# A change to a kernel

A Trainium2 kernel in Tile for eight cores. Each change is traced through the code before it is run; then its result is given, and at the end why.

## The inputs

From the reference program:

~~~python
kernel_name = 'mk_seq_preln_d1_jaxref_r4_71c0b6'
~~~

The reference program's inputs, by name, type and shape, before any split over the cores:

~~~text
L0_attn_X: bfloat16 [8, 512, 256]
L0_attn_Wq: bfloat16 [256, 1024]
L0_attn_Wk: bfloat16 [256, 256]
L0_attn_Wv: bfloat16 [256, 256]
L0_attn_Wo: bfloat16 [1024, 256]
L0_ffn_ln1_g: bfloat16 [256]
L0_ffn_ln1_b: bfloat16 [256]
L0_ffn_w1: bfloat16 [1024, 256]
L0_ffn_b1: bfloat16 [1024]
L0_ffn_ln2_g: bfloat16 [1024]
L0_ffn_ln2_b: bfloat16 [1024]
L0_ffn_w2: bfloat16 [256, 1024]
L0_ffn_b2: bfloat16 [256]
~~~

## The kernel

This version passes the check below.

~~~python
from contextlib import ExitStack
import ml_dtypes
import numpy as np
import concourse.bass as bass
from concourse import mybir
from concourse.libnrt import PhysicalAddress, get_dma_mask_from_physical, logical_to_physical_core_id
BF = mybir.dt.bfloat16
F32 = mybir.dt.float32
ALU = mybir.AluOpType
ACT = mybir.ActivationFunctionType
AX = mybir.AxisListType
ET = mybir.EngineType
NT = 7
QW = 55
KW = 122
EPS = 1e-5
BIG = 1e30
def input_shard_spec():
    return {"L0_attn_X": (("core_a", "core_b", "hbm"), None, None)}
def bcast(ap, dims):
    return bass.AP(tensor=ap.tensor, offset=ap.offset, ap=[ap.ap[0]] + dims)
def kernel(tc, ins, outs):
    nc = tc.nc
    x = ins["L0_attn_X"]
    out = outs[0]
    q = np.arange(64)[:, None]
    k = np.arange(128)[None, :]
    ok0 = k <= q
    ok1 = (k <= q + 64) & ((k < 4) | (k >= q + 1))
    j = k - 4
    ok2 = (j < 0) | ((q <= j) & (j <= q + 63))
    ml = np.stack([np.where(o, 0.0, -BIG) for o in (ok0, ok1, ok2)], 1)
    ml = np.concatenate([ml, ml], 0).astype(ml_dtypes.bfloat16)
    qq = np.arange(512)[:, None]
    kk_ = np.arange(512)[None, :]
    mf = np.where((kk_ <= qq) & ((kk_ < 4) | (kk_ >= qq - 63)), 0.0, -3e38).astype(ml_dtypes.bfloat16)
    ident_d = nc.inline_tensor(np.eye(128).astype(ml_dtypes.bfloat16), name="ident_c")
    ml_d = nc.inline_tensor(ml.reshape(128, 384), name="maskl_c")
    mf_d = nc.inline_tensor(mf, name="maskf_c")
    with (
        tc.sbuf_pool(name="const", bufs=1) as cp,
        tc.sbuf_pool(name="work", bufs=2) as wp,
        tc.psum_pool(name="psum", bufs=1) as pp,
        ExitStack() as es,
    ):
        xt = cp.tile([128, 4, 256], BF, name="xt")
        xv = x[0].rearrange("(i p) d -> p i d", p=128)
        nc.sync.dma_start(out=xt[:, 0:2, :], in_=xv[:, 0:2, :])
        nc.scalar.dma_start(out=xt[:, 2:4, :], in_=xv[:, 2:4, :])
        ident = cp.tile([128, 128], BF, name="ident")
        nc.scalar.dma_start(out=ident[:], in_=ident_d[:, :])
        wk = cp.tile([128, 2, 256], BF, name="wk")
        wv = cp.tile([128, 2, 256], BF, name="wv")
        wq = cp.tile([128, 2, 1024], BF, name="wq")
        nc.scalar.dma_start(out=wk[:], in_=ins["L0_attn_Wk"].rearrange("(k p) n -> p k n", p=128))
        wqv = ins["L0_attn_Wq"].rearrange("(k p) (cc half c d) -> k cc half p c d", p=128, cc=2, half=2, c=4)
        wqd = wq[:].rearrange("p k (cc c half d) -> k cc half p c d", cc=2, half=2, c=4)
        for cc in range(2):
            for half in range(2):
                for kk in range(2):
                    nc.sync.dma_start(out=wqd[kk, cc, half], in_=wqv[kk, cc, half])
        nc.scalar.dma_start(out=wv[:], in_=ins["L0_attn_Wv"].rearrange("(k p) n -> p k n", p=128))
        maskl = cp.tile([128, 3, 128], BF, name="maskl")
        nc.sync.dma_start(out=maskl[:].rearrange("p a b -> p (a b)"), in_=ml_d[:, :])
        pid = nc.gpsimd.partition_id()
        own = cp.tile([128, 512], BF, name="own")
        og = cp.tile([128, 1], BF, name="og")
        nc.gpsimd.dma_start(out=own[:, 0:256], in_=ins["L0_ffn_w1"][bass.ds(pid * 128, 128), :])
        nc.gpsimd.dma_start(
            out=own[:, 256:512].rearrange("p (c h) -> p c h", c=2),
            in_=ins["L0_ffn_w2"].rearrange("(c p) h -> p c h", p=128)[:, :, bass.ds(pid * 128, 128)],
        )
        vecs = cp.tile([32, 128], BF, name="vecs")
        nc.vector.memset(vecs[:], 0.0)
        for name, r0, n in (
            ("ln1_g", 0, 2),
            ("ln1_b", 2, 2),
            ("b1", 4, 8),
            ("ln2_g", 12, 8),
            ("ln2_b", 20, 8),
        ):
            nc.sync.dma_start(
                out=vecs[r0 : r0 + n, :],
                in_=ins["L0_ffn_" + name].rearrange("(n p) -> n p", p=128),
            )
        b2row = cp.tile([1, 256], BF, name="b2row")
        nc.sync.dma_start(out=b2row[:], in_=ins["L0_ffn_b2"].rearrange("(o n) -> o n", o=1))
        wo = cp.tile([128, 8, 256], BF, name="wo")
        wov = ins["L0_attn_Wo"].rearrange("(cc half c d) n -> cc half d c n", cc=2, half=2, c=4, d=64)
        for cc in range(2):
            for half in range(2):
                nc.sync.dma_start(
                    out=wo[half * 64 : half * 64 + 64, cc * 4 : cc * 4 + 4, :], in_=wov[cc, half]
                )
        maskf = cp.tile([128, 4, 512], BF, name="maskf")
        nc.sync.dma_start(out=maskf[:], in_=mf_d.rearrange("(i p) n -> p i n", p=128))
        ones = cp.tile([128, 128], BF, name="ones")
        nc.vector.memset(ones[:], 1.0)
        ones32 = cp.tile([128, 128], F32, name="ones32")
        nc.vector.memset(ones32[:], 1.0)
        mhalf = cp.tile([128, 2], F32, name="mhalf")
        nc.vector.memset(mhalf[:], -0.5)
        xT = cp.tile([128, 2, 520], BF, name="xT")
        qT = cp.tile([128, 8, 520], BF, name="qT")
        kp = cp.tile([128, 2, 520], BF, name="kp")
        v = cp.tile([128, 8, 4, 65], BF, name="v")
        rall = cp.tile([128, 9, 2, 4], F32, name="rall")
        w2g = cp.tile([128, 8, 256], BF, name="w2g")
        for t in (xT[:, :, 512:520], qT[:, :, 512:520], kp[:, :, 512:520]):
            nc.vector.memset(t, 0.0)
        for t in (v[:, :, :, 64:65], rall[:]):
            nc.vector.memset(t, 1.0)
        def warm(n):
            wt = pp.tile([128, 512], F32, name="warm", tag="s", bufs=2)
            for i in range(n):
                nc.tensor.matmul(
                    wt[:], lhsT=ones[:], rhs=bcast(ones[:, 0:1], [[0, 4], [1, 128]]), start=True, stop=True
                )
        wall = cp.tile([128, 8, 768], BF, name="wall")
        mineW = cp.tile([128, 768], BF, name="mineW")
        aall = cp.tile([128, 8, 2], F32, name="aall")
        every = [cp.tile([128, 8, 256], BF, name="every%d" % i) for i in range(4)]
        mine = [cp.tile([128, 256], BF, name="mine%d" % i) for i in range(4)]
        cl = es.enter_context(
            tc.collective(
                replica_groups=[list(range(8))],
                shared_outs=[aall[:], wall[:]] + [e[:] for e in every],
                sems=6,
            )
        )
        st4 = cp.tile([128, 4, 6], F32, name="st4")
        mv4 = cp.tile([128, 4, 2], F32, name="mv4")
        rs4 = cp.tile([128, 4], F32, name="rs4")
        xn = cp.tile([128, 4, 256], BF, name="xn")
        def norm1_stats():
            for i in range(2):
                nc.vector.bn_stats(out=st4[:, i, :], in_=xt[:, i, :])
            for i in range(4):
                nc.vector.bn_aggr(out=mv4[:, i, :], in_=st4[:, i, :])
                if i < 2:
                    nc.vector.bn_stats(out=st4[:, i + 2, :], in_=xt[:, i + 2, :])
                if i % 2 == 1:
                    rs = rs4[:, i - 1 : i + 1]
                    nc.vector.tensor_scalar(
                        out=rs, in0=mv4[:, i - 1 : i + 1, 1], scalar1=EPS, scalar2=None, op0=ALU.add
                    )
                    nc.gpsimd.tensor_tensor(out=rs, in0=rs, in1=mhalf[:], op=ALU.pow)
        def norm1(h):
            pT = pp.tile([128, 2, 256], BF, name="pT", tag="s", bufs=2)
            for e in range(2):
                i = 2 * h + e
                nc.vector.tensor_scalar(
                    out=xn[:, i, :],
                    in0=xt[:, i, :],
                    scalar1=mv4[:, i, 0:1],
                    scalar2=rs4[:, i : i + 1],
                    op0=ALU.subtract,
                    op1=ALU.mult,
                )
                for c in range(2):
                    nc.tensor.transpose(
                        pT[:, c, e * 128 : e * 128 + 128], xn[:, i, c * 128 : c * 128 + 128], ident[:]
                    )
            dst = xT[:, :, h * 256 : h * 256 + 256]
            if h == 0:
                nc.scalar.copy(out=dst, in_=pT[:])
            else:
                nc.vector.tensor_copy(out=dst, in_=pT[:])
        def queries(h, c):
            pq = pp.tile([128, 2, 256], F32, name="pq", tag="o" if h == 0 and c < 4 else "y", bufs=2)
            for e in range(2):
                for kk in range(2):
                    nc.tensor.matmul(
                        pq[:, e, :],
                        lhsT=wq[:, kk, (c + e) * 128 : (c + e) * 128 + 128],
                        rhs=xT[:, kk, h * 256 : h * 256 + 256],
                        start=kk == 0,
                        stop=kk == 1,
                    )
            dst = qT[:, c : c + 2, h * 256 : h * 256 + 256]
            if c % 4 == 0:
                nc.scalar.copy(out=dst, in_=pq[:])
            else:
                nc.vector.tensor_copy(out=dst, in_=pq[:])
        kA = cp.tile([128, 2, NT, KW], BF, name="kA")
        def keys():
            for cc in range(2):
                pk = pp.tile([128, 512], F32, name="pk", tag="s", bufs=2)
                for kk in range(2):
                    nc.tensor.matmul(
                        pk[:],
                        lhsT=wk[:, kk, cc * 128 : cc * 128 + 128],
                        rhs=xT[:, kk, 0:512],
                        start=kk == 0,
                        stop=kk == 1,
                    )
                if cc == 0:
                    nc.scalar.copy(out=kp[:, cc, 0:512], in_=pk[:])
                else:
                    nc.vector.tensor_copy(out=kp[:, cc, 0:512], in_=pk[:])
            for cc in range(2):
                nc.vector.tensor_copy(out=kA[:, cc, :, 0:4], in_=bcast(kp[:, cc, 0:4], [[0, NT], [1, 4]]))
                nc.vector.tensor_copy(
                    out=kA[:, cc, :, 4:KW], in_=bcast(kp[:, cc, 65:66], [[QW, NT], [1, 118]])
                )
        def vals(t2):
            pv = pp.tile([128, 2, 4, 64], F32, name="pv", tag="y" if t2 else "o", bufs=2)
            for e in range(2):
                t = t2 * 2 + e
                off, n = (0, 128) if t == 0 else (6 + t * QW, KW)
                for kk in range(2):
                    nc.tensor.matmul(
                        pv[0:n, e, :, :],
                        lhsT=xT[:, kk, off : off + n],
                        rhs=wv[:, kk, :],
                        start=kk == 0,
                        stop=kk == 1,
                    )
            if t2 == 0:
                nc.scalar.copy(out=v[:, 0, :, 0:64], in_=pv[:, 0, :, :])
                nc.scalar.copy(out=v[0:KW, 1, :, 0:64], in_=pv[0:KW, 1, :, :])
            else:
                nc.scalar.copy(out=v[0:KW, t2 * 2 : t2 * 2 + 2, :, 0:64], in_=pv[0:KW])
            t0 = max(t2 * 2, 1)
            n = t2 * 2 + 2 - t0
            nc.vector.tensor_copy(
                out=v[0:4, t0 : t0 + n, :, 0:64], in_=bcast(v[0:4, 0, :, 0:64], [[0, n], [65, 4], [1, 64]])
            )
        yT = cp.tile([128, 8, 520], BF, name="yT")
        units = [(0, 0, 64, 0, 64), (0, 1, 128, 64, 64)] + [(t, 2, KW, 73 + QW * t, QW) for t in range(1, 8)]
        def scores(ui):
            t, mi, nk, q0, nq = units[ui]
            ps = pp.tile([128, 2, 512], F32, name="ps_s", tag="s", bufs=2)
            for half in range(2):
                hs = slice(half * 64, half * 64 + nq)
                nc.tensor.matmul(
                    ps[0:nk, half, 0 : 8 * nq],
                    lhsT=maskl[hs, mi, 0:nk],
                    rhs=bcast(ident[hs, half * 64 : half * 64 + 1], [[0, 8], [1, nq]]),
                    start=True,
                    stop=False,
                )
            for cc in range(2):
                for half in range(2):
                    hs = slice(half * 64, half * 64 + 64)
                    nc.tensor.matmul(
                        ps[0:nk, half, cc * 4 * nq : (cc + 1) * 4 * nq],
                        lhsT=kp[hs, cc, 0:nk] if t == 0 else kA[hs, cc, t - 1, :],
                        rhs=qT[hs, cc * 4 : cc * 4 + 4, q0 : q0 + nq],
                        start=False,
                        stop=cc == 1,
                    )
            p = wp.tile([128, 2, 512], BF, name="p", bufs=3)
            nc.scalar.activation(
                out=p[0:nk, :, 0 : 8 * nq], in_=ps[0:nk, :, 0 : 8 * nq], func=ACT.Exp, scale=0.125
            )
            return p
        yns = {}
        def values(ui, pm):
            t, mi, nk, q0, nq = units[ui]
            yn = wp.tile([128, 2, 2, 2, 64], BF, name="yn", bufs=4)
            yns[ui] = yn
            for cc in range(2):
                po = pp.tile([128, 2, 2, 65], F32, name="po", tag="o", bufs=2)
                for half in range(2):
                    for hp in range(2):
                        o = cc * 4 * nq + hp * 2 * nq
                        nc.tensor.matmul(
                            po[0 : 2 * nq, hp, half, :],
                            lhsT=pm[0:nk, half, o : o + 2 * nq],
                            rhs=v[0:nk, t, cc * 2 + half, :],
                            start=True,
                            stop=True,
                        )
                r = rall[0 : 2 * nq, ui, cc, :]
                nc.vector.reciprocal(
                    out=r.rearrange("p (a b) -> p a b", a=2), in_=po[0 : 2 * nq, :, :, 64]
                )
                nc.vector.tensor_tensor(
                    out=yn[0 : 2 * nq, cc].rearrange("p a b d -> p (a b) d"),
                    in0=po[0 : 2 * nq].rearrange("p a b d -> p (a b) d")[:, :, 0:64],
                    in1=bcast(r, [[1, 4], [0, 64]]),
                    op=ALU.mult,
                )
        def turn(ui):
            t, mi, nk, q0, nq = units[ui]
            yn = yns[ui]
            py = pp.tile([128, 8 * 64], BF, name="py", tag="y", bufs=2)
            for cc in range(2):
                for hp in range(2):
                    o = (cc * 4 + hp * 2) * nq
                    nc.tensor.transpose(
                        py[:, o : o + 2 * nq],
                        yn[0 : 2 * nq, cc, hp].rearrange("p b d -> p (b d)"),
                        ident[0 : 2 * nq, 0 : 2 * nq],
                    )
            dst = yT[:, :, q0 : q0 + nq]
            pv = py[:, 0 : 8 * nq].rearrange("p (c q) -> p c q", q=nq)
            if ui >= 7:
                nc.vector.tensor_copy(out=dst, in_=pv)
            else:
                nc.scalar.copy(out=dst, in_=pv)
        av = cp.tile([128, 2], F32, name="av")
        vc = cp.tile([128, 32], F32, name="vc")
        vcb = cp.tile([128, 32], BF, name="vcb")
        def ternary_sums():
            asum = cp.tile([128, 2], F32, name="asum")
            junk = cp.tile([128, 512], BF, name="junk")
            for i in range(2):
                fs = slice(i * 256, i * 256 + 256)
                nc.vector.scalar_tensor_tensor(
                    out=junk[:, fs],
                    in0=own[:, fs],
                    scalar=-1.0,
                    in1=own[:, fs],
                    op0=ALU.mult,
                    op1=ALU.max,
                    accum_out=asum[:, i : i + 1],
                )
            cl.remote_dma_broadcast_einops(
                aall[:], asum[:], remote_sem=cl.sems[4], repeat="R p f -> S p R f"
            )
            cl.wait_inc(cl.sems[4], 16, acquire=[aall[:]])
        def ternary_weights():
            pa = pp.tile([128, 8, 2], F32, name="pa", tag="y", bufs=2)
            nc.tensor.matmul(
                pa[:].rearrange("p r w -> p (r w)"),
                lhsT=ones32[:],
                rhs=aall[:].rearrange("p r w -> p (r w)"),
                start=True,
                stop=True,
            )
            thr = cp.tile([128, 4], F32, name="thr")
            nc.vector.tensor_reduce(
                out=av[:], in_=pa[:].rearrange("p r w -> p w r"), axis=AX.X, op=ALU.add
            )
            nc.vector.tensor_scalar(
                out=av[:], in0=av[:], scalar1=1.0 / 262144, scalar2=1e-5, op0=ALU.mult, op1=ALU.max
            )
            nc.vector.tensor_scalar(out=thr[:, 0:2], in0=av[:], scalar1=0.5, scalar2=None, op0=ALU.mult)
            nc.vector.tensor_scalar(out=thr[:, 2:4], in0=av[:], scalar1=-0.5, scalar2=None, op0=ALU.mult)
            lo = cp.tile([128, 512], BF, name="lo")
            hi = cp.tile([128, 512], BF, name="hi")
            hls.extend([lo, hi, thr])
        def ternary_split(i):
            lo, hi, thr = hls
            fs = slice(i * 256, i * 256 + 256)
            nc.gpsimd.tensor_scalar(
                out=lo[:, fs], in0=own[:, fs], scalar1=thr[:, 2 + i : 3 + i], scalar2=None, op0=ALU.is_lt
            )
            nc.gpsimd.tensor_scalar(
                out=hi[:, fs], in0=own[:, fs], scalar1=thr[:, i : i + 1], scalar2=None, op0=ALU.is_gt
            )
            nc.gpsimd.tensor_tensor(out=hi[:, fs], in0=hi[:, fs], in1=lo[:, fs], op=ALU.subtract)
        hls = []
        def ternary_send():
            hi = hls[1]
            pw = pp.tile([128, 512], BF, name="pw", tag="y", bufs=2)
            for c in range(4):
                nc.tensor.transpose(pw[:, c * 128 : c * 128 + 128], hi[:, c * 128 : c * 128 + 128], ident[:])
            nc.scalar.copy(out=mineW[:, 0:512], in_=pw[:])
            ogf = cp.tile([128, 1], F32, name="ogf")
            nc.vector.tensor_copy(out=ogf[:], in_=og[:])
            nc.vector.tensor_scalar(
                out=mineW[:, 512:768], in0=mineW[:, 256:512], scalar1=ogf[:], scalar2=None, op0=ALU.mult
            )
            cl.remote_dma_broadcast_einops(
                wall[:], mineW[:], remote_sem=cl.sems[5], repeat="R p f -> S p R f"
            )
            cl.wait_inc(cl.sems[5], 16, acquire=[wall[:]])
        bfull = cp.tile([128, 256], F32, name="bfull")
        gs = cp.tile([128, 256], F32, name="gs")
        def vectors():
            pvec = pp.tile([128, 32], BF, name="pvec", tag="y", bufs=2)
            nc.tensor.transpose(pvec[:], vecs[:], ident[0:32, 0:32])
            nc.vector.tensor_copy(out=vc[:], in_=pvec[:])
            nc.vector.tensor_copy(out=vcb[:], in_=vc[:])
        def rows():
            pgb = pp.tile([128, 2, 256], F32, name="pgb", tag="s", bufs=2)
            for w in range(2):
                for jj in range(8):
                    nc.tensor.matmul(
                        pgb[:, w, :],
                        lhsT=ones[:] if w == 0 else bcast(vcb[:, 20 + jj : 21 + jj], [[0, 128]]),
                        rhs=wall[:, jj, 512:768] if w == 0 else wall[:, jj, 256:512],
                        start=jj == 0,
                        stop=jj == 7,
                    )
            nc.scalar.activation(out=gs[:], in_=pgb[:, 0, :], func=ACT.Copy, scale=1.0 / 1024)
            nc.scalar.activation(out=bfull[:], in_=pgb[:, 1, :], func=ACT.Copy, scale=av[:, 1:2])
        def center(eng, jjs):
            for jj in jjs:
                eng.tensor_tensor(
                    out=w2g[:, jj, :], in0=wall[:, jj, 512:768], in1=gs[:], op=ALU.subtract
                )
        def rows2():
            pb2 = pp.tile([128, 256], F32, name="pb2", tag="s", bufs=2)
            nc.tensor.matmul(pb2[:], lhsT=ones[0:1, :], rhs=b2row[:], start=True, stop=True)
            nc.vector.tensor_tensor(out=bfull[:], in0=bfull[:], in1=pb2[:], op=ALU.add)
        yT4 = yT[:, :, 0:512].rearrange("p c (i q) -> p c i q", q=128)
        x2 = cp.tile([128, 4, 256], F32, name="x2")
        zz = cp.tile([128, 4, 256], BF, name="zz")
        hT = cp.tile([128, 2, 512], BF, name="hT")
        uT = cp.tile([128, 8, 4, 129], BF, name="uT")
        nc.vector.memset(uT[:, :, :, 128:129], 1.0)
        def project(i):
            po = pp.tile([128, 256], F32, name="pw_o", tag="y" if i in (0, 1) else "s", bufs=2)
            for c in range(8):
                nc.tensor.matmul(
                    po[:], lhsT=yT4[:, c, i, :], rhs=wo[:, c, :], start=c == 0, stop=c == 7
                )
            nc.vector.tensor_tensor(out=x2[:, i, :], in0=po[:], in1=xt[:, i, :], op=ALU.add)
            st = wp.tile([128, 6], F32, name="st", bufs=4)
            mv = wp.tile([128, 2], F32, name="mv", bufs=4)
            rs = wp.tile([128, 1], F32, name="rs", bufs=4)
            nc.vector.bn_stats(out=st[:], in_=x2[:, i, :])
            nc.vector.bn_aggr(out=mv[:], in_=st[:])
            nc.vector.tensor_scalar(
                out=rs[:], in0=mv[:, 1:2], scalar1=1.0 + EPS, scalar2=EPS * EPS, op0=ALU.mult, op1=ALU.add
            )
            nc.gpsimd.tensor_tensor(out=rs[:], in0=rs[:], in1=mhalf[:, 0:1], op=ALU.pow)
            mvs[i] = (mv, rs)
        mvs = {}
        def standard(i):
            mv, rs = mvs[i]
            nc.vector.tensor_scalar(
                out=zz[:, i, :], in0=x2[:, i, :], scalar1=mv[:, 0:1], scalar2=rs[:], op0=ALU.subtract, op1=ALU.mult
            )
        def addb(i):
            nc.gpsimd.tensor_tensor(out=x2[:, i, :], in0=x2[:, i, :], in1=bfull[:], op=ALU.add)
        def turn_hidden(i2):
            pz = pp.tile([128, 2, 256], BF, name="pz", tag="y", bufs=2)
            for e in range(2):
                i = i2 * 2 + e
                for c in range(2):
                    nc.tensor.transpose(
                        pz[:, c, e * 128 : e * 128 + 128], zz[:, i, c * 128 : c * 128 + 128], ident[:]
                    )
            ts = slice(i2 * 256, i2 * 256 + 256)
            for c in range(2):
                nc.vector.tensor_scalar(
                    out=hT[:, c, ts],
                    in0=pz[:, c, :],
                    scalar1=vc[:, c : c + 1],
                    scalar2=vc[:, 2 + c : 3 + c],
                    op0=ALU.mult,
                    op1=ALU.add,
                )
        def hidden(i2, j2s=range(4)):
            ts = slice(i2 * 256, i2 * 256 + 256)
            for j2 in j2s:
                for e in range(2):
                    jj = j2 * 2 + e
                    pu = pp.tile([128, 256], F32, name="pu", tag="oy"[jj % 2], bufs=2)
                    for c in range(2):
                        nc.tensor.matmul(
                            pu[:],
                            lhsT=wall[:, jj, c * 128 : c * 128 + 128],
                            rhs=hT[:, c, ts],
                            start=c == 0,
                            stop=c == 1,
                        )
                    nc.scalar.activation(
                        out=uT[:, jj, i2 * 2 : i2 * 2 + 2, 0:128],
                        in_=pu[:].rearrange("p (e q) -> p e q", e=2),
                        func=ACT.Gelu,
                        scale=av[:, 0:1],
                        bias=vc[:, 4 + jj : 5 + jj],
                    )
        def guard():
            ok = cp.tile([128, 72], F32, name="ok")
            cnt = cp.tile([128, 1], F32, name="cnt")
            rf = rall[:].rearrange("p a b c -> p (a b c)")
            nc.vector.tensor_scalar(out=ok[:], in0=rf, scalar1=1e-30, scalar2=None, op0=ALU.is_gt)
            nc.vector.scalar_tensor_tensor(
                out=ok[:], in0=rf, scalar=1e30, in1=ok[:], op0=ALU.is_lt, op1=ALU.mult, accum_out=cnt[:]
            )
            return cnt
        def verdict(cnt):
            bad = cp.tile([1, 1], mybir.dt.int32, name="bad")
            pc = pp.tile([1, 1], F32, name="pc", tag="s", bufs=2)
            nc.tensor.matmul(pc[:], lhsT=cnt[:], rhs=ones32[:, 0:1], start=True, stop=True)
            nc.vector.tensor_scalar(
                out=bad[:], in0=pc[:], scalar1=128 * 72 - 0.5, scalar2=None, op0=ALU.is_lt
            )
            return bad
        def redo(bad):
            flag = nc.values_load(
                bad[0:1, 0:1], engines=[ET.PE, ET.DVE, ET.Activation, ET.Pool, ET.SP], min_val=0, max_val=1
            )
            with tc.If(flag > 0):
                vp = cp.tile([128, 4, 2, 128], BF, name="vp")
                for t in range(4):
                    pv = pp.tile([128, 256], F32, name="pvf", tag="o", bufs=2)
                    for kk in range(2):
                        nc.tensor.matmul(
                            pv[:],
                            lhsT=xT[:, kk, t * 128 : t * 128 + 128],
                            rhs=wv[:, kk, :],
                            start=kk == 0,
                            stop=kk == 1,
                        )
                    nc.vector.tensor_copy(out=vp[:, t].rearrange("p a b -> p (a b)"), in_=pv[:])
                kf = cp.tile([128, 512], BF, name="kf")
                vf = cp.tile([128, 4, 128], BF, name="vf")
                with tc.For_i(0, 2) as cc:
                    nc.vector.tensor_copy(out=kf[:], in_=kp[:, bass.ds(cc, 1), 0:512])
                    nc.vector.tensor_copy(out=vf[:], in_=vp[:, :, bass.ds(cc, 1), :])
                    with tc.For_i(0, 4) as c4:
                        with tc.For_i(0, 4) as i:
                            exact(kf, vf, cc * 4 + c4, i)
                with tc.For_i(0, 4) as i:
                    project(bass.ds(i, 1))
                    standard(bass.ds(i, 1))
                addb(0)
                turn_hidden(0)
                hidden(0)
        def exact(kf, vf, c, i):
            qf = wp.tile([128, 128], BF, name="qf", bufs=2)
            qv = qT[:, :, 0:512].rearrange("p c (i q) -> p c i q", q=128)
            nc.vector.tensor_copy(out=qf[:], in_=qv[:, bass.ds(c, 1), bass.ds(i, 1), :])
            for half in range(2):
                hs = slice(half * 64, half * 64 + 64)
                ps = pp.tile([128, 512], F32, name="psf", tag="o", bufs=2)
                nc.tensor.matmul(ps[:], lhsT=qf[hs, :], rhs=kf[hs, :], start=True, stop=True)
                sm = wp.tile([128, 512], F32, name="smf", bufs=2)
                mx = wp.tile([128, 4], F32, name="mxf", bufs=2)
                pr = wp.tile([128, 512], BF, name="prf", bufs=2)
                pt = wp.tile([128, 4, 128], BF, name="ptf", bufs=2)
                nc.vector.tensor_tensor(out=sm[:], in0=ps[:], in1=maskf[:, bass.ds(i, 1), :], op=ALU.add)
                nc.vector.tensor_reduce(out=mx[:, 0:1], in_=sm[:], axis=AX.X, op=ALU.max)
                nc.vector.tensor_scalar(
                    out=mx[:, 1:2], in0=mx[:, 0:1], scalar1=-0.125, scalar2=None, op0=ALU.mult
                )
                nc.scalar.activation(
                    out=sm[:], in_=sm[:], func=ACT.Exp, scale=0.125, bias=mx[:, 1:2], accum_out=mx[:, 2:3]
                )
                nc.vector.reciprocal(out=mx[:, 3:4], in_=mx[:, 2:3])
                nc.vector.tensor_scalar(
                    out=pr[:], in0=sm[:], scalar1=mx[:, 3:4], scalar2=None, op0=ALU.mult
                )
                pq = pp.tile([128, 4, 128], BF, name="pqf", tag="y", bufs=2)
                for t in range(4):
                    nc.tensor.transpose(pq[:, t, :], pr[:, t * 128 : t * 128 + 128], ident[:])
                nc.vector.tensor_copy(out=pt[:], in_=pq[:])
                po = pp.tile([128, 128], F32, name="pof", tag="y", bufs=2)
                for t in range(4):
                    nc.tensor.matmul(po[:], lhsT=vf[:, t, :], rhs=pt[:, t, :], start=t == 0, stop=t == 3)
                yv = yT[hs, :, 0:512].rearrange("p c (i q) -> p c i q", q=128)
                nc.vector.tensor_copy(out=yv[:, bass.ds(c, 1), bass.ds(i, 1), :], in_=po[hs, :])
        pfs = {}
        def final_stats(i):
            pg = pp.tile([128, 129], F32, name="pg", tag="s", bufs=2)
            for jj in range(8):
                lhs = uT[:, jj, i, 0:128]
                nc.tensor.matmul(pg[:], lhsT=lhs, rhs=uT[:, jj, i, :], start=jj == 0, stop=jj == 7)
            sc = wp.tile([128, 8], F32, name="sc", bufs=4)
            pfs[i] = sc
            jk = wp.tile([128, 128], F32, name="jk", bufs=2)
            nc.vector.tensor_scalar(
                out=sc[:, 1:2], in0=pg[:, 128:129], scalar1=1.0 / 1024, scalar2=None, op0=ALU.mult
            )
            nc.vector.scalar_tensor_tensor(
                out=jk[:], in0=pg[:, 0:128], scalar=1.0 / 1024, in1=ident[:], op0=ALU.mult, op1=ALU.mult, accum_out=sc[:, 0:1]
            )
            nc.vector.tensor_scalar(
                out=sc[:, 2:3], in0=sc[:, 1:2], scalar1=sc[:, 1:2], scalar2=EPS, op0=ALU.mult, op1=ALU.subtract
            )
            nc.vector.tensor_tensor(out=sc[:, 3:4], in0=sc[:, 0:1], in1=sc[:, 2:3], op=ALU.subtract)
            nc.gpsimd.tensor_tensor(out=sc[:, 4:5], in0=sc[:, 3:4], in1=mhalf[:, 0:1], op=ALU.pow)
        def final(i):
            sc = pfs[i]
            pf = pp.tile([128, 256], F32, name="pf", tag="s", bufs=2)
            for jj in range(8):
                lhs = uT[:, jj, i, 0:128]
                nc.tensor.matmul(pf[:], lhsT=lhs, rhs=w2g[:, jj, :], start=jj == 0, stop=jj == 7)
            nc.vector.tensor_tensor(out=sc[:, 5:6], in0=sc[:, 4:5], in1=av[:, 1:2], op=ALU.mult)
            nc.vector.scalar_tensor_tensor(
                out=mine[i][:], in0=pf[:], scalar=sc[:, 5:6], in1=x2[:, i, :], op0=ALU.mult, op1=ALU.add
            )
        def send(i):
            ov = out[:, i * 128 : i * 128 + 128, :].rearrange("r p d -> p r d")
            for arm in tc.SwitchCoreId([ET.Pool, ET.SP]):
                lg = arm.logical
                rank = lg % 8
                if rank == 0:
                    n = 0
                    for r in range(1, 8):
                        s = logical_to_physical_core_id(lg + r, arm.node_id_4, trn_type="TRN2")
                        n += bin(get_dma_mask_from_physical(s, arm.pa.phys)).count("1")
                    cl.wait_inc(cl.sems[i], n, acquire=[every[i][:]])
                    nc.sync.dma_start(out=ov[:, 1:8, :], in_=every[i][:, 1:8, :])
                    nc.sync.dma_start(out=ov[:, 0, :], in_=mine[i][:])
                else:
                    dst = PhysicalAddress.from_phys(
                        logical_to_physical_core_id(lg - rank, arm.node_id_4, trn_type="TRN2")
                    )
                    cl.remote_dma(
                        every[i][:, rank, :],
                        mine[i][:],
                        remote_sem=cl.sems[i],
                        pid=dst.pnc,
                        routing_id=dst.rid,
                        dma_engine_mask=get_dma_mask_from_physical(arm.pa.phys, dst.phys),
                    )
        with tc.manual_schedule():
            warm(13)
            norm1_stats()
            nc.gpsimd.dma_start(
                out=og[:], in_=ins["L0_ffn_ln2_g"].rearrange("(p o) -> p o", o=1)[bass.ds(pid * 128, 128), :]
            )
            norm1(0)
            norm1(1)
            ternary_sums()
            queries(0, 0)
            queries(0, 2)
            queries(0, 4)
            queries(0, 6)
            keys()
            vals(0)
            ps = {}
            for ui in range(12):
                if ui < 9:
                    ps[ui] = scores(ui)
                if ui >= 3:
                    turn(ui - 3)
                if 1 <= ui < 10:
                    values(ui - 1, ps[ui - 1])
                if ui == 0:
                    queries(1, 0)
                    queries(1, 2)
                    vectors()
                if ui == 1:
                    queries(1, 4)
                    queries(1, 6)
                    ternary_weights()
                    ternary_split(0)
                if ui == 2:
                    vals(1)
                    ternary_split(1)
                if ui == 3:
                    vals(2)
                if ui == 5:
                    ternary_send()
                    vals(3)
                    project(0)
                if ui == 6:
                    standard(0)
                if ui == 8:
                    project(1)
                if ui == 9:
                    standard(1)
                    cnt = guard()
                if ui == 10:
                    rows()
                    turn_hidden(0)
            rows2()
            center(nc.gpsimd, [0, 1, 2])
            project(2)
            hidden(0, [0])
            project(3)
            standard(2)
            bad = verdict(cnt)
            hidden(0, [1, 2])
            standard(3)
            addb(0)
        redo(bad)
        with tc.manual_schedule():
            turn_hidden(1)
            hidden(0, [3])
            center(nc.vector, [3, 4, 5, 6, 7])
            hidden(1, [0])
            addb(1)
            final_stats(0)
            addb(2)
            hidden(1, [1])
            final(0)
            hidden(1, [2])
            final_stats(1)
            send(0)
            addb(3)
            hidden(1, [3])
            final(1)
            send(1)
            for i in (2, 3):
                final_stats(i)
                final(i)
                send(i)
~~~

## The check

Each version is built for the chip and then run in the instruction-level simulator with its race detector on. The run must end, and the outputs must be finite and agree with the reference within bounds. A version can fail by a data race, a semaphore race, a deadlock, NaN or inf, wrong values, a read of memory that it has not written, or a refusal by the build. The simulator fills memory that was never written with NaN and refuses most reads of bytes that still belong to an earlier tile. Tile gives a tile its slot at its first write; tiles of one tag take their slots in the order in which the code first writes them, while other ready work may be reordered; a deadlock over slots is found when the kernel is built.

## Change 1, to the kernel above

~~~diff
--- before.py
+++ after.py
@@ -375,19 +375,20 @@
             nc.tensor.transpose(pvec[:], vecs[:], ident[0:32, 0:32])
             nc.vector.tensor_copy(out=vc[:], in_=pvec[:])
             nc.vector.tensor_copy(out=vcb[:], in_=vc[:])
-        def rows():
-            pgb = pp.tile([128, 2, 256], F32, name="pgb", tag="s", bufs=2)
-            for w in range(2):
-                for jj in range(8):
-                    nc.tensor.matmul(
-                        pgb[:, w, :],
-                        lhsT=ones[:] if w == 0 else bcast(vcb[:, 20 + jj : 21 + jj], [[0, 128]]),
-                        rhs=wall[:, jj, 512:768] if w == 0 else wall[:, jj, 256:512],
-                        start=jj == 0,
-                        stop=jj == 7,
-                    )
-            nc.scalar.activation(out=gs[:], in_=pgb[:, 0, :], func=ACT.Copy, scale=1.0 / 1024)
-            nc.scalar.activation(out=bfull[:], in_=pgb[:, 1, :], func=ACT.Copy, scale=av[:, 1:2])
+        def rows(w):
+            pgb = pp.tile([128, 256], F32, name="pgb", tag="s", bufs=2)
+            for jj in range(8):
+                nc.tensor.matmul(
+                    pgb[:],
+                    lhsT=ones[:] if w == 0 else bcast(vcb[:, 20 + jj : 21 + jj], [[0, 128]]),
+                    rhs=wall[:, jj, 512:768] if w == 0 else wall[:, jj, 256:512],
+                    start=jj == 0,
+                    stop=jj == 7,
+                )
+            if w == 0:
+                nc.scalar.activation(out=gs[:], in_=pgb[:], func=ACT.Copy, scale=1.0 / 1024)
+            else:
+                nc.scalar.activation(out=bfull[:], in_=pgb[:], func=ACT.Copy, scale=av[:, 1:2])
         def center(eng, jjs):
             for jj in jjs:
                 eng.tensor_tensor(
@@ -409,6 +410,10 @@
                 nc.tensor.matmul(
                     po[:], lhsT=yT4[:, c, i, :], rhs=wo[:, c, :], start=c == 0, stop=c == 7
                 )
+            pos[0] = po
+        pos = {}
+        def residual(i):
+            po = pos[0]
             nc.vector.tensor_tensor(out=x2[:, i, :], in0=po[:], in1=xt[:, i, :], op=ALU.add)
             st = wp.tile([128, 6], F32, name="st", bufs=4)
             mv = wp.tile([128, 2], F32, name="mv", bufs=4)
@@ -511,6 +516,7 @@
                             exact(kf, vf, cc * 4 + c4, i)
                 with tc.For_i(0, 4) as i:
                     project(bass.ds(i, 1))
+                    residual(bass.ds(i, 1))
                     standard(bass.ds(i, 1))
                 addb(0)
                 turn_hidden(0)
@@ -550,7 +556,7 @@
                 nc.vector.tensor_copy(out=yv[:, bass.ds(c, 1), bass.ds(i, 1), :], in_=po[hs, :])
         pfs = {}
         def final_stats(i):
-            pg = pp.tile([128, 129], F32, name="pg", tag="s", bufs=2)
+            pg = pp.tile([128, 129], F32, name="pg", tag="y", bufs=2)
             for jj in range(8):
                 lhs = uT[:, jj, i, 0:128]
                 nc.tensor.matmul(pg[:], lhsT=lhs, rhs=uT[:, jj, i, :], start=jj == 0, stop=jj == 7)
@@ -588,9 +594,9 @@
                     for r in range(1, 8):
                         s = logical_to_physical_core_id(lg + r, arm.node_id_4, trn_type="TRN2")
                         n += bin(get_dma_mask_from_physical(s, arm.pa.phys)).count("1")
+                    nc.sync.dma_start(out=ov[:, 0, :], in_=mine[i][:])
                     cl.wait_inc(cl.sems[i], n, acquire=[every[i][:]])
                     nc.sync.dma_start(out=ov[:, 1:8, :], in_=every[i][:, 1:8, :])
-                    nc.sync.dma_start(out=ov[:, 0, :], in_=mine[i][:])
                 else:
                     dst = PhysicalAddress.from_phys(
                         logical_to_physical_core_id(lg - rank, arm.node_id_4, trn_type="TRN2")
@@ -619,46 +625,49 @@
             keys()
             vals(0)
             ps = {}
-            for ui in range(12):
-                if ui < 9:
-                    ps[ui] = scores(ui)
-                if ui >= 3:
-                    turn(ui - 3)
-                if 1 <= ui < 10:
+            for ui in range(9):
+                ps[ui] = scores(ui)
+                if ui >= 1:
                     values(ui - 1, ps[ui - 1])
+                if ui >= 2:
+                    turn(ui - 2)
+                if ui < 4:
+                    queries(1, ui * 2)
                 if ui == 0:
-                    queries(1, 0)
-                    queries(1, 2)
-                    vectors()
-                if ui == 1:
-                    queries(1, 4)
-                    queries(1, 6)
                     ternary_weights()
                     ternary_split(0)
+                    ternary_split(1)
                 if ui == 2:
+                    vectors()
+                if ui == 3:
                     vals(1)
-                    ternary_split(1)
-                if ui == 3:
+                if ui == 4:
+                    ternary_send()
+                if ui == 5:
                     vals(2)
-                if ui == 5:
-                    ternary_send()
-                    vals(3)
                     project(0)
+                    residual(0)
                 if ui == 6:
                     standard(0)
-                if ui == 8:
+                if ui == 7:
+                    vals(3)
                     project(1)
-                if ui == 9:
-                    standard(1)
-                    cnt = guard()
-                if ui == 10:
-                    rows()
-                    turn_hidden(0)
+                    residual(1)
+            standard(1)
+            rows(0)
+            values(8, ps[8])
+            turn(7)
+            project(2)
+            cnt = guard()
+            center(nc.gpsimd, [0, 1])
+            turn(8)
+            residual(2)
+            turn_hidden(0)
+            rows(1)
             rows2()
-            center(nc.gpsimd, [0, 1, 2])
-            project(2)
+            project(3)
             hidden(0, [0])
-            project(3)
+            residual(3)
             standard(2)
             bad = verdict(cnt)
             hidden(0, [1, 2])
@@ -668,7 +677,7 @@
         with tc.manual_schedule():
             turn_hidden(1)
             hidden(0, [3])
-            center(nc.vector, [3, 4, 5, 6, 7])
+            center(nc.vector, [2, 3, 4, 5, 6, 7])
             hidden(1, [0])
             addb(1)
             final_stats(0)
~~~

### Trace

1. The hunks, in order.
 - `rows()` becomes `rows(w)`: one `[128, 256]` F32 tile in tag `s` per call. It writes `gs` for w=0 and `bfull` for w=1.
 - `project(i)` now ends with `pos[0] = po`. The new `residual(i)` reads `pos[0]` and writes `x2` and `mvs[i]`.
 - `redo` gains a `residual` call.
 - `pg` moves from tag `s` to tag `y`.
 - In `send`, the DMA of `mine[i]` moves ahead of `cl.wait_inc`.
 - The main loop shrinks to 9 trips, with `turn`, `queries`, `vals` and the ternary calls at new trips.
 - The tail is rewritten, with `project(2)` and `project(3)` separated from their residuals.
 - `center` is split as [0, 1] on gpsimd and [2..7] on vector.

2. `rows(w)`: is any operand illegal, or a result missing? The output is 256 fp32, 1 KiB, inside one bank. Each call opens one group with `start=jj == 0` in its own tile, so the two groups no longer share a tile. The Trainium skill's PSUM page says a first matmul clears bits over the whole bank and its quadrants, and separate tiles keep that harmless. Tag `s` stays sized by `ps_s`, 2×512×4 = 4 KiB or 2 banks. That gives 2×2 for `s`, 2 for `o` and 2 for `y`, which is 8 banks, unchanged.

3. `pos`: is the name set before use? `pos = {}` runs in the kernel body before any call of `project`. Every `residual` follows a `project`: 0, 1, 2 and 3 in the schedule, and one pair per trip in `redo`. Between `project(2)` and `residual(2)` no other `project` is called. Between `project(3)` and `residual(3)` only `hidden(0, [0])` runs. So `pos[0]` is always the right tile. `mvs[2]` and `mvs[3]` are set before `standard(2)` and `standard(3)`.

4. Do the `y` slots close with `pg` there? `hidden` uses `tag="oy"[jj % 2]`, and each `pu` is read by its own activation at once. `pg` is 129×4 = 516 bytes, one bank. Its DVE reads follow in the same call, and the last is the `scalar_tensor_tensor` over `pg[:, 0:128]`. The next `y` tile comes after them. `pf` stays in `s`.

5. `send`: does `mine[i]` go out before it is written? `final(i)` writes `mine[i][:]` with a DVE instruction before `send(i)`, and Tile tracks that tile. The moved DMA writes `ov[:, 0, :]`, disjoint from `ov[:, 1:8, :]`. The read of `every[i]` still follows `cl.wait_inc(cl.sems[i], n, acquire=[every[i][:]])`, with the same count n. No semaphore changes its meaning.

6. Main loop, scores. At ui=0, `scores(0)` reads queries 0..63. Query columns from 256 up first matter at ui=4, where q0 = 73+165 = 238 and the end is 293. `queries(1, ui * 2)` runs at ui=0..3 with c=0, 2, 4, 6, so all eight heads are ready before `scores(4)`. ui=3 spans 183..237, covered by h=0.

7. Values against `vals`. At trip ui, `values(ui-1)` uses t=ui-2 from unit 2 on.
 - ui=3: values(2), t=1, from `vals(0)`.
 - ui=4: values(3), t=2; `vals(1)` ran at ui=3.
 - ui=6: values(5), t=4; `vals(2)` ran at ui=5.
 - ui=8: values(7), t=6; `vals(3)` ran at ui=7.
 - After the loop: values(8), t=7, also from `vals(3)`.

8. Turns against values and projections. At ui=2, `turn(0)` uses `yns[0]` from ui=1. At ui=8, `turn(6)` follows values(6) of ui=7. `turn(7)` and `turn(8)` follow `values(7)` and `values(8)`. Columns needed:
 - `project(0)`, 0..127, needs units 0 and 1, turned by ui=3; it runs at ui=5.
 - `project(1)`, 128..255, needs units 2..4. Unit 4 is turned at ui=6, and the projection is at ui=7.
 - `project(2)`, 256..383: is `turn(7)` needed? Unit 6 covers 348..402 and was turned at ui=8, so it suffices. Unit 7 starts at 403.
 - `project(3)`, 384..511, follows `turn(8)`, which covers 458..512.

9. Could the early `project(2)` deadlock tag `s`? First writes run scores(7), scores(8), rows(0), project(2), rows(1), rows2, project(3), verdict, with two slots.
 - rows(0) takes the slot of scores(7), freed by its Exp.
 - project(2) takes that of scores(8), freed likewise.
 - rows(1) takes that of rows(0), freed by the `gs` activation inside `rows(0)`.
 - rows2 takes that of project(2), whose last reader is the add in `residual(2)`, written before `rows2()`.
 - project(3) takes that of rows(1), freed by the `bfull` activation.
 - verdict takes that of rows2, freed by the `bfull` add.

 No release lies behind the write that needs it. In `y`, `turn(8)` and `turn_hidden(0)` are each drained in their own call. `p` has 3 slots with at most two live; `yn` has 4 with about two live.

10. Ternary chain. `ternary_weights` at ui=0 has `aall` from `cl.wait_inc(cl.sems[4], 16, acquire=[aall[:]])` in `ternary_sums`. Both splits follow with `hls` filled and `thr` written. `ternary_send` at ui=4 reads both halves of `hi` and acquires `wall` before `rows(0)`. `og` is loaded earlier. `vectors` at ui=2 fills `vc` and `vcb` before `rows(1)` and `turn_hidden(0)`. Every core sends before it waits, so the exchange has no cycle.

11. Guard and centering. `guard` reads all of `rall`; `values(8)` now stands before it, so ui=8 is included. `center(nc.gpsimd, [0, 1])` comes after `rows(0)` wrote `gs` and touches only SBUF, as GpSimd must. The two lists cover 0..7 once, before `final(0)`. `bfull` is written by `rows(1)`, then added to by `rows2`, then read by `addb(0)`.

12. `redo`: does the split alter it? `residual(bass.ds(i, 1))` sits between `project` and `standard`, with the same indices and key that the undivided function used. The first halves of `hT` and `uT` are redone as before.

13. Weighing: no fault was found. The riskiest new access is the `s` tile of `project(2)`, held across `rows(1)`'s write. `residual(2)` standing before `rows2()` closes it, and `turn(6)` at ui=8 closes its `yT` columns. The forecast is a pass; the remaining doubt lies in the builder's handling of the new order.

Verdict before the run: it passes the check (chance of passing: 88 in 100).

### Result

The version passed the check.

## Why change 1 passed

A near version read memory that it had not written, or went out of bounds:

~~~text
concourse.bass_interp.WorkerFailure: Worker process crashed during simulation: 2 (exit code 1), 3 (exit code 1), 4 (exit code 1), 5 (exit code 1), 6 (exit code 1), 7 (exit code 1), 8 (exit code 1)
Worker 2 raised RuntimeError: Attempt to read data for sbuf tensor w2g_156 (id: 26) accessed memory that's uninitialized
(The other workers' errors are in this exception's `raised`, and on stderr.)
~~~

From that version to this one:

~~~diff
--- before.py
+++ after.py
@@ -678,5 +678,5 @@
             turn_hidden(1)
             hidden(0, [3])
-            center(nc.vector, [3, 4, 5, 6, 7])
+            center(nc.vector, [2, 3, 4, 5, 6, 7])
             hidden(1, [0])
             addb(1)
~~~

The riskiest point is coverage of `w2g`. `final(i)` runs `for jj in range(8)` with `rhs=w2g[:, jj, :]`, and only `center` writes that tile: it has no memset. Change 1 shortens the gpsimd call from `center(nc.gpsimd, [0, 1, 2])` to `center(nc.gpsimd, [0, 1])`, so index 2 must move to the other call. `center(nc.vector, [2, 3, 4, 5, 6, 7])` takes it, 2 + 6 = 8 slices, each written once and all before `final(0)` in code order.

The near version kept `[3, 4, 5, 6, 7]` there: 2 + 5 = 7 slices, and `w2g[:, 2, :]` was never written. Its message names `w2g_156` as uninitialized, and the only differing line is that list. The message gives neither reader nor index; the matmul in `final(0)` at `jj` = 2 is the likely first reader. Before the change, 3 + 5 = 8 slices protected the same read.

The deciding rule is the check's: a version can fail by a read of memory that it has not written. Slice 2's inputs, `wall[:, 2, 512:768]` and `gs`, are ready by then, since `rows(0)` precedes both `center` calls.

On a chip. No chip run of this version is shown, and a pass in the simulator leaves that open.

The trace in hindsight. The forecast was right. Step 11 decided it with "The two lists cover 0..7 once, before `final(0)`": 2 indices plus 6 make 8, the line the near version lacked. At least two statements in it are false, and neither changes the verdict. Step 6's "all eight heads" are the eight 128-row chunks of `qT`: the 1024 columns of `wq` hold sixteen heads of 64, two to a chunk. Step 13's "held across `rows(1)`'s write" is wrong as well, since the last reader of that tile, the add in `residual(2)`, stands before `rows(1)` in the code. Recounted: `project(2)` needs 256..383, which units 4 to 6 (238..402) cover, and `turn(6)` runs at ui=8; the `s` order of step 9 alternates between two slots with each release earlier. Step 13 named the `s` tile of `project(2)` as riskiest, while the near run points at `w2g`, which step 11 had already closed. The pass settles step 13's doubt about the new order for build and simulator only.

To carry over. When a change shortens one index list of a loop that is split between engines, add up all the lists against the range that the consumer reads, here `range(8)` over a tile with no memset.
